# A change to a kernel

A Trainium2 kernel in raw Bass. Each change is traced through the code before it is run; then its result is given, and at the end why.

## The inputs

From the reference program:

~~~python
kernel_name = 'mk_gnn_resnorm_d1_gnn_r32_bc9e4c'
_drawn_inputs = setup_inputs
def setup_inputs(seed: int=0):
    np.random.seed(seed)
    _w = jnp.asarray
    def _rec_inputs():
        import jax
        import jax.numpy as jnp
        _gk = jax.random.key(seed)
        x = -2.02e-05 + 0.1 * jax.random.normal(jax.random.fold_in(_gk, 1), (50000, 64), jnp.float32)
        src = jax.random.randint(jax.random.fold_in(_gk, 2), (50000,), 0, 50000, jnp.int32)
        dst = jnp.minimum((50000 * jax.random.uniform(jax.random.fold_in(_gk, 3), (50000,)) ** 2.0).astype(jnp.int32), 49999)
        _o = jnp.argsort(dst, stable=True)
        src = src[_o]
        dst = dst[_o]
        edge_type_20 = jax.random.randint(jax.random.fold_in(_gk, 12), (50000,), 0, 20, jnp.int32)
        return (x, src, dst, edge_type_20)
    x, src, dst, edge_type_20 = _rec_inputs()
    def _L0_gnn_setup():
        import jax, jax.numpy as jnp
        import numpy as np
        N_ENT = 3125
        N_REL = 20
        N_EDGE = 31250
        C = 64
        N_HOPS = 2
        EPS = 1e-12
        def _agg(ent, rel, head, tail, etype, fc_w, fc_b):
            n = ent.shape[0]
            a_input = jnp.concatenate([ent[head], ent[tail]], axis=-1)
            e_input = jnp.sum((a_input @ fc_w.T + fc_b) * rel[etype], axis=-1)
            e = jax.nn.leaky_relu(e_input, negative_slope=0.2)
            m = jax.ops.segment_max(e, head, num_segments=n)
            exp_e = jnp.exp(e - m[head])
            denom = jax.ops.segment_sum(exp_e, head, num_segments=n)
            alpha = exp_e / denom[head]
            agg = jax.ops.segment_sum(ent[tail] * alpha[:, None], head, num_segments=n)
            return agg + ent
        key = jax.random.key(seed)
        k1, k2, k3, k4, k5 = jax.random.split(key, 5)
        entity_emb = jax.random.normal(k1, (N_ENT, C), dtype=jnp.float32) * 0.1
        relation_emb = jax.random.normal(k2, (N_REL, C), dtype=jnp.float32) * 0.1
        edge_index = jax.random.randint(k3, (2, N_EDGE), 0, N_ENT, dtype=jnp.int64)
        edge_type = jax.random.randint(k4, (N_EDGE,), 0, N_REL, dtype=jnp.int64)
        fc_w = jax.random.normal(k5, (C, 2 * C), dtype=jnp.float32) * (1.0 / np.sqrt(2 * C))
        fc_b = jnp.zeros((C,), dtype=jnp.float32)
        return {'entity_emb': entity_emb, 'relation_emb': relation_emb, 'edge_index': edge_index, 'edge_type': edge_type, 'fc_w': fc_w, 'fc_b': fc_b}
    _L0_gnn_all = _L0_gnn_setup()
    _L0_gnn_in = {k: v for k, v in _L0_gnn_all.items() if k in ('relation_emb', 'fc_w', 'fc_b')}
    del _L0_gnn_all
    return {'x': x, 'src': src, 'dst': dst, 'edge_type_20': edge_type_20, 'L0_gnn_relation_emb': _L0_gnn_in['relation_emb'], 'L0_gnn_fc_w': _L0_gnn_in['fc_w'], 'L0_gnn_fc_b': _L0_gnn_in['fc_b']}
def setup_inputs(seed=0):
    import zlib
    import numpy as np
    out = dict(_drawn_inputs(seed))
    spreads = {'L0_gnn_fc_b': (0.0, 0.8)}
    factors = {'L0_gnn_relation_emb': 3.756, 'L0_gnn_fc_w': 4.319}
    for name, (base, spread) in spreads.items():
        noise = np.random.default_rng([zlib.crc32(name.encode()), seed]).standard_normal(out[name].shape)
        drawn = base * np.exp(spread * noise) if base else spread * noise
        out[name] = jnp.asarray(drawn.astype(out[name].dtype))
    for name, factor in factors.items():
        out[name] = (out[name] * factor).astype(out[name].dtype)
    return out
~~~

## The kernel

This version passes the check below. Parts that the changes do not touch are left out, as marked.

~~~python
import itertools
import struct
from contextlib import ExitStack
import concourse.bass as bass
from concourse import mybir
F32, F16, I32, U32 = mybir.dt.float32, mybir.dt.float16, mybir.dt.int32, mybir.dt.uint32
ALU = mybir.AluOpType
ACT = mybir.ActivationFunctionType
AX = mybir.AxisListType
P = 128
BIG = 1.0e30
FAR = 4.0e6
# ... lines 13 to 19 left out
        self.eng, self.sem, self.base = eng, sem, 0
# ... lines 21 to 29 left out
    def __call__(self, ins, meanwhile=None):
# ... lines 31 to 35 left out
def build_gnn(nc, x, src, dst, etype, rel, fc_w, fc_b, out):
    N, C = x.shape
    E = src.shape[0]
    R = rel.shape[0]
    K = 14
    T = 2 * K * -(-max(N, E) // (P * 2 * K))
    NCH = T // K
    G = K // 2
    NPAD = P * T
    HI = NPAD // P
    CO = C + 1
    B0 = CO
    A0 = CO + R
    WT, WE = CO + R, CO + 2 * R
    full, rest = (E // T, E % T)
    PN, KN = 125, 16
    TN = N // PN
    NCN = TN // KN
# ... lines 54 to 63 left out
    rows1 = dram("rows1", [NPAD + N, WE])
    head_xs = dram("head_xs", [NPAD, C])
# ... lines 66 to 69 left out
    with ctx:
        def sb(name, shape, dt=F32):
            return ctx.enter_context(nc.sbuf_tensor(name, shape, dt))
        def pb(name, shape, dt=F32):
            return ctx.enter_context(nc.psum_tensor(name, shape, dt))
        def sem(name):
            return ctx.enter_context(nc.semaphore(name))
# ... lines 77 to 84 left out
        ident = sb("ident", [P, P])
        ident_h = sb("ident_h", [P, P], F16)
        ones = sb("ones", [P, P])
        before = sb("before", [P, P])
        lastp = sb("lastp", [P, P])
        step_p = sb("step_p", [P, P])
        after = sb("after", [P, P])
# ... lines 92 to 138 left out
        cut = sb("cut", [P, T])
        in_first = sb("in_first", [P, T])
        first_end = sb("first_end", [P, T])
# ... lines 142 to 160 left out
        rowO = carve(2, K, WE)
# ... lines 162 to 188 left out
        SM = sb("SM", [P, CO + 1, K + 1])
        S, mb = SM[:, 0:CO, :], SM[:, CO, :]
        cap = sb("cap", [P, CO + 1, K])
        capm = sb("capm", [P, K])
        part = sb("part", [P, CO + 1])
        first = sb("first", [P, CO + 1])
        ss = sb("ss", [P, K])
        rs = sb("rs", [P, K])
        mean = sb("mean", [P, K])
        rd = sb("rd", [P, K])
        done_x = sb("done_x", [P, 2, K, C])
        vT = sb("vT", [P, KN // 2 * P])
        dg = sb("dg", [P, 2, P])
        wt = sb("wt", [P, P])
# ... lines 203 to 209 stand in the diff
        first_A = counts[:, WE + C:WE + C + R]
        last_row = totals[:, 0:WE]
        earlier = starts[:, 0:P]
        not_earlier = starts[:, P:2 * P]
        KT = 4
        psR = [pb(f"psR{b}", [P, 512]) for b in range(2)]
        psT = pb("psT", [P, 4, 512])
        psP = pb("psP", [P, 2, 512])
        psM = psT[:, 3, :]
        psX = psR[0][:, 0:K]
        psC = psR[0][:, 0:HI]
# ... lines 221 to 237 left out
        s_mat = sem("small_matrix_ready")
        s_bc = sem("small_matrix_done")
# ... lines 240 to 284 left out
        s_v = sem("rows_for_projection")
# ... lines 286 to 290 left out
        s_out = sem("projections_copied")
        s_kept = sem("projections_kept")
        s_spread = sem("head_projections_spread")
        s_row = sem("edge_rows_ready")
        s_dump = [sem(f"edge_rows_stored{b}") for b in range(2)]
        s_wr = [sem(f"node_rows_written{b}") for b in range(2)]
        s_dl = sem("exponents_ready")
        s_ex = sem("exponentials_ready")
        s_sq = sem("rows_to_square")
# ... lines 300 to 305 stand in the diff
        s_sw = sem("seam_written")
        block = ctx.enter_context(nc.Block())
        NP2, NN2 = NCH // 2, NCN // 2
        NPL = NN2
        assert NCN == 2 * NPL + 1 and NCH >= NCN + 3 and NPL + 2 == NP2
        def steps(eng, body, n, at=0):
# ... lines 312 to 314 left out
        def cols(j, n=K):
            return bass.ds(j * n, n)
        node_halves = ((0, PS), (PS, PN))
        def edges_in(eng, a, n, done):
            for lo, hi in ((0, PS), (PS, full)):
                eng.dma_start(raw[lo:hi, n, :], a[lo * T:hi * T].rearrange("(p t) -> p t", t=T)).then_inc(done, 16)
            eng.dma_start(raw[full:P, n, 0:rest], a[full * T:E].rearrange("(p t) -> p t", p=1)).then_inc(done, 16)
# ... lines 322 to 338 left out
        def _(sp):
# ... lines 340 to 358 left out
            def nodes(i, static):
# ... lines 360 to 384 left out
            def node_out(j, b):
                sp.wait_ge(s_node, j + 1)
                for to, of in ((r1v, xr), (ov, xc)):
                    for lo, hi in node_halves:
                        sp.dma_start(to[lo:hi, cols(j, KN), :], of[lo:hi, b, :, :]).then_inc(s_n2[b], 16)
# ... lines 390 to 399 left out
            def dump(j, b):
                sp.wait_ge(s_out, j + 1)
                sp.sem_inc(s_turn_sp, 1)
                sp.dma_start(re[:, cols(j), :], rowO[:, b, :, :]).then_inc(s_dump[b], 16)
# ... lines 404 to 439 left out
            def heads(i, static):
                for b in range(2):
                    j = i * 2 + b
                    sp.wait_ge(s_idx, NCH + j + 1)
# ... lines 444 to 450 left out
            for b in range(2):
                sp.wait_ge(s_n2[b], NST2 * (NN2 + 1 - b))
                sp.wait_ge(s_dump[b], 16 * NP2)
                sp.wait_ge(s_xst[b], 16 * NP2)
            sp.wait_ge(s_sw, 32)
        @block.gpsimd
        def _(pool):
# ... lines 458 to 477 left out
            gp.memset(nR[:, :, :, C:CO], 1.0).then_inc(s_const, 1)
# ... lines 479 to 487 left out
            for of, to in ((iota_i[:, 0:R], iota_r), (node_i, node_f), (spot_i, spot_f), (lo_i, lo_id)):
                gp.tensor_copy(to[:, :], of[:, :]).then_inc(s_set, 1)
# ... lines 490 to 495 left out
            def gather(j, b, n, tab, to):
                for k in range(K):
                    pool.indirect_dma_start(
                        out=to[:, b, k, 0:tab.shape[1]], out_offset=None, in_=tab,
                        in_offset=bass.IndirectOffsetOnAxis(ap=gi[:, b, n, k:k + 1].bitcast(U32), axis=0),
# ... lines 501 to 504 left out
            gp.memset(rowO[:, :, :, C:CO], 1.0).then_inc(s_const, 1)
# ... lines 506 to 512 left out
            steps(pool, both, NP2)
            pool.wait_ge(s_si, 1)
            pool.indirect_dma_start(
                out=seam_row, out_offset=None, in_=rows0,
                in_offset=bass.IndirectOffsetOnAxis(ap=seam_i[:, 0:1].bitcast(U32), axis=0)).then_inc(s_sg, 16)
            for b in range(2):
                pool.wait_ge(s_dump[b], 16 * NP2)
                pool.wait_ge(s_xst[b], 16 * NP2)
            pool.wait_ge(s_si, 2)
            pool.indirect_dma_start(
# ... lines 523 to 532 stand in the diff
                gather(j, b, 1, rows1, rowT)
            def write(j, b):
                pool.wait_ge(s_row, j + 1)
                pool.sem_inc(s_turn, 1)
                for k in range(K):
                    pool.indirect_dma_start(
                        out=out, out_offset=bass.IndirectOffsetOnAxis(ap=place[:, b, k:k + 1].bitcast(U32), axis=0),
# ... lines 540 to 545 stand in the diff
                    tails(i * 2 + b + 2, b)
                    write(i * 2 + b, b)
            steps(pool, pair, NP2 - 1)
            write(NCH - 2, 0)
            write(NCH - 1, 1)
            for b in range(2):
                pool.wait_ge(s_wr[b], 16 * K * NP2)
            pool.wait_ge(s_si, 3)
            pool.indirect_dma_start(
                out=out, out_offset=bass.IndirectOffsetOnAxis(ap=seam_i[:, 4:5].bitcast(U32), axis=0),
                in_=rowO[:, 0, 0, 0:C], in_offset=None, bounds_check=N - 1, oob_is_err=False).then_inc(s_sw, 16)
            pool.wait_ge(s_sw, 32)
        @block.tensor
        def _(pe):
            te = nc.tensor
            pe.wait_ge(s_const, 18)
            def weights():
                pe.wait_ge(s_wts, 16 * 4)
                pe.wait_ge(s_set, 9)
                for n in range(2):
                    te.matmul(psM[:, n * R:(n + 1) * R], w_sb[:, 1 - n, :, :].rearrange("o n c -> o (n c)"), relT[:, :],
                              start=True, stop=True).then_inc(s_bc, 1)
                te.matmul(psM[:, 2 * R:3 * R], bias_rep[:, :], relT[:, :], start=True, stop=True).then_inc(s_bc, 1)
# ... lines 569 to 579 left out
            def products(n, parts, c, pr):
# ... lines 581 to 585 left out
                pe.sem_inc(pr, 1)
# ... lines 587 to 617 left out
            done = 0
# ... lines 619 to 630 left out
            for n in range(3):
                pe.wait_ge(s_mat, n + 1)
                te.matmul(psM[:, n * P:(n + 1) * P], ones[:, :], dg[:, n % 2, :], start=True, stop=True).then_inc(s_bc, 1)
            def project(j, b):
                pe.wait_ge(s_v, j + 1)
                pe.sem_inc(s_turn_pe, 1)
                transposes(lambda k: done_x[:, b, 2 * k:2 * k + 2, :].rearrange("p k c -> p (k c)"), G, P, 2 * C, s_tr)
                pe.wait_ge(s_trc, j + 1)
                pe.wait_ge(s_pre, NCN + 1 + j)
                products(G, P, 2 * C, s_pr)
# ... lines 641 to 649 left out
            def look(j, sums):
                pe.wait_ge(s_hot, j + 1)
                pe.sem_inc(s_turn_pe, 1)
                if isinstance(j, int) and 0 < j < 4:
                    pe.wait_ge(s_rank, j)
                for g in range(4):
                    w = min(4 * P, (K - 4 * g) * P)
                    if not (isinstance(j, int) and j == 0 and g < 2):
                        pe.wait_ge(s_took, j * 4 + g - 1)
                    for c in range(HB):
                        for n in range(2):
                            te.matmul(psR[g % 2][0:HH, 0:w], row_t[:, n, c, :], hot_lo[:, c, 4 * g * P:4 * g * P + w],
                                             start=c == 0 and n == 0, stop=c == HB - 1 and n == 1)
                    pe.drain()
                    pe.sem_inc(s_look, 1)
                pe.wait_ge(s_took, j * 4 + 4)
                pe.sem_inc(s_turn_pe, 1)
                if not (isinstance(j, int) and j < 4):
                    pe.wait_ge(s_rank, j)
                for k in range(K):
                    te.matmul(sums[:, k:k + 1], chosen[0:HH, k * P:(k + 1) * P], ones[0:HH, 0:1], start=True, stop=True)
                pe.drain()
                pe.sem_inc(s_sum, 1)
            def first_hop(i, static):
                for b in range(2):
                    count(i * 2 + b, static, 0)
                    project(i * 2 + b, b)
                    count(i * 2 + b, static, 1)
            pe.wait_ge(s_digc, 1)
            steps(pe, first_hop, NPL)
            pe.wait_ge(s_map, 1)
            te.matmul(psR[0][:, 0:HI], lastp[:, :], counts[:, :], start=True, stop=True).then_inc(s_mapd, 1)
            pe.wait_ge(s_map, 2)
# ... lines 683 to 689 stand in the diff
                pe.wait_ge(s_mat, 3 + 3 * h + 1)
                te.matmul(psM[:, 0:P], ones[:, :], dg[:, 0, :], start=True, stop=True).then_inc(s_bc, 1)
                pe.wait_ge(s_mat, 3 + 3 * h + 2)
                te.transpose(psM[:, P:2 * P], sx[:, :], ident[:, :]).then_inc(s_bc, 1)
# ... lines 694 to 705 stand in the diff
                    steps(pe, ahead, NPL)
                    look(NCH - 1, psM)
        @block.scalar
        def _(act):
            sc_ = nc.scalar
            act.wait_ge(s_clean, 1)
# ... lines 712 to 719 left out
            act.wait_ge(s_bc, 3)
            sc_.copy(V[0:C, 0:2 * R], psM[0:C, 0:2 * R]).then_inc(s_v2, 1)
            sc_.copy(V[C:P, 2 * R:4 * R], psM[C:P, 0:2 * R]).then_inc(s_v2, 1)
            sc_.copy(bias_row[:, R:2 * R], psM[:, 2 * R:3 * R]).then_inc(s_v2, 1)
            act.wait_ge(s_v2, 5)
            def bias_in():
                sc_.copy(psP[:, :, 0:KN // 2 * 2 * R].rearrange("p n (k r) -> p n k r", r=2 * R),
                         bias_row[:, :].unsqueeze(1).unsqueeze(1).to_broadcast([P, 2, KN // 2, 2 * R])).then_inc(s_pre, 1)
            bias_in()
            def copies(tr, done, out_sem, n, w, parts, link_sem, rows):
                nb = -(-n // KT)
                for t in range(nb):
                    k0, k1 = t * KT, min((t + 1) * KT, n)
                    act.wait_ge(tr, done + t + 1)
                    o = w[0:rows, k0 * P:k1 * P].rearrange("p (k q) -> p k q", q=P)[:, :, 0:parts]
                    i = psT[0:rows, t, 0:(k1 - k0) * P].rearrange("p (k q) -> p k q", q=P)[:, :, 0:parts]
                    sc_.copy(o, i).then_inc(out_sem if t == nb - 1 else link_sem, 1)
            NB, NBN = -(-G // KT), -(-KN // 2 // KT)
            def node(j):
# ... lines 739 to 741 left out
                for t in range(NBN):
                    act.wait_ge(s_ntr, j * NBN + t + 1)
                    o = vT[:, t * KT * P:(t + 1) * KT * P].rearrange("p (k q) -> p k q", q=P)[:, :, 0:PN]
                    sc_.copy(o, psT[:, t, :].rearrange("p (k q) -> p k q", q=P)[:, :, 0:PN]).then_inc(
# ... lines 746 to 749 left out
                sc_.copy(nR[0:PN, b, :, 0:C], xs[0:PN, b, :, :]).then_inc(s_act, 1)
                act.wait_ge(s_npr, j + 1)
                pr = psP[0:PN, :, 0:KN // 2 * 2 * R].rearrange("p n (k r) -> p n k r", r=2 * R)
                sc_.copy(nR[0:PN, b, :, B0:WE].rearrange("p (n k) r -> p n k r", n=2), pr).then_inc(s_nb, 1)
                act.wait_ge(s_nb, j + 1)
                bias_in()
            def node_square(j, b):
                act.wait_ge(s_cen, j + 1)
                sc_.activation(nsq[0:PN, :, :], xc[0:PN, b, :, :], ACT.Square).then_inc(s_nsq, 1)
            def node_root(j):
                act.wait_ge(s_nroot, 2 * j + 1)
                sc_.activation(ns[0:PN, 2, :], ns[0:PN, 0, :], ACT.Sqrt).then_inc(s_nrt, 1)
            def node_deviation(j):
                act.wait_ge(s_nroot, 2 * j + 2)
                sc_.activation(ns[0:PN, 3, :], ns[0:PN, 1, :], ACT.Sqrt, bias=eps[0:PN, :], scale=1.0 / C).then_inc(s_nrt, 1)
            def signs(j, static, part):
                t0, n = counted(j, static)
                s0 = t0 if static else 2 * MORE
                for k in (range(KS // 2), range(KS // 2, n - KS // 4), range(n - KS // 4, n))[part]:
# ... lines 769 to 771 left out
                    sc_.activation(sign_hi[:, (s0 + k) % KS, :], iota_h[:, :], ACT.Sign,
                                   bias=half_hi[:, bass.ds(t0 + k, 1)]).then_inc(s_sgn, 1)
            def projected(j, b):
                act.wait_ge(s_pr, j + 1)
                if not (isinstance(j, int) and j < 2):
                    act.wait_ge(s_kept, j)
                for n in range(2):
                    k0, k1 = 2 * KT * n, min(2 * KT * (n + 1), K)
                    last = sc_.copy(rowO[:, b, k0:k1, B0:WE],
                                    psP[:, n, 0:(k1 - k0) * 2 * R].rearrange("p (k r) -> p k r", r=2 * R))
                last.then_inc(s_out, 1)
                act.wait_ge(s_out, j + 1)
                bias_in()
            for n in range(NCN):
                node(n)
            for h in range(2):
                nr = 1 + h
                r0 = (0, NCH + 1)[h]
# ... lines 790 to 796 stand in the diff
                    sc_.copy(decay[:, :, 1:K + 1], ex[:, 0:1, :].to_broadcast([P, CO, K])).then_inc(s_ex, 1)
                    if h == 0:
# ... lines 799 to 804 stand in the diff
                        signs(j, static, 0)
                    for n in range(nr):
                        act.wait_ge(s_sq, r0 + j * nr + n + 1)
# ... lines 808 to 815 stand in the diff
                        node_deviation(j)
                    if columns:
                        signs(j, static, 2)
                    if h == 0:
                        if not (static and b == 0):
                            projected(j - 1, 1 - b)
                        act.wait_ge(s_v, j + 1)
                        if not static:
                            act.wait_ge(s_dump[b], 16 * i)
                        sc_.copy(rowO[:, b, :, 0:C], done_x[:, b, :, :]).then_inc(s_act, 1)
                        copies(s_tr, j * NB, s_trc, G, vT, P, s_act, 2 * C)
                def pair(i, static, chunk=chunk):
                    chunk(i * 2, 0, static, i)
                    chunk(i * 2 + 1, 1, static, i)
# ... lines 830 to 844 stand in the diff
                    sc_.activation(rs[:, 0:1], ss[:, 0:1], ACT.Sqrt).then_inc(s_rt, 1)
# ... lines 846 to 851 stand in the diff
            ve = nc.vector
            link = Link(dve, s_dve)
            def wide(a, n=K, c=C, p=P):
                return a.unsqueeze(2).to_broadcast([p, n, c])
            dve.wait_ge(s_const, 18)
            link(ve.tensor_copy(iota_h[:, :], iota_i[:, :]))
            link(ve.tensor_copy(ident_h[:, :], ident[:, :]))
# ... lines 859 to 881 left out
            def node_centre(j, b, i, kept):
                X = xr[0:PN, b, :, 0:C]
# ... lines 884 to 887 left out
                ve.scalar_tensor_tensor(xc[0:PN, b, :, :], wide(kept_m if kept else m, KN, C, PN), 1.0 / C, X,
                                        ALU.mult, ALU.subtract).then_inc(s_cen, 1)
# ... lines 890 to 905 left out
            def node_rows(j, b, kept):
# ... lines 907 to 914 left out
                ve.tensor_tensor(xc[0:PN, b, :, :], xc[0:PN, b, :, :], wide(t_, KN, C, PN), ALU.mult).then_inc(s_node, 1)
# ... lines 916 to 942 left out
            def kinds_3():
                if at["left"]:
                    step, _ = at["left"]
                    ya, yb = sides(kinds[:, :], step)
                    of = half(delta[:, :], step)
# ... lines 948 to 1009 left out
            def indices(j, b, h):
                if h == 0:
                    link(ve.tensor_copy(gi[:, b, 0, :], head_i[:, cols(j)]))
                    ve.tensor_copy(gi[:, b, 1, :], tail_i[:, cols(j)]).then_inc(s_idx, 1)
                else:
                    ve.tensor_scalar(gi[:, b, 1, :], tail_row[:, cols(j)], 4.0, None, ALU.mult).then_inc(s_idx, 1)
            def row_table():
# ... lines 1017 to 1023 left out
                ve.tensor_tensor(totals[:, 1:HI], spread[:, 1:HI], spread[:, 0:HI - 1], ALU.subtract).then_inc(s_map, 1)
# ... lines 1025 to 1040 left out
            def hots(j, b, i):
                dve.wait_ge(s_digl[b], 16 * (i + 1))
                if not (isinstance(j, int) and j == 0):
                    dve.wait_ge(s_took, j * 4)
                lows = tail_d[:, b, :, 0, :]
                for c in range(HB):
                    ve.tensor_scalar(hot_lo[:, c, :].rearrange("p (k q) -> p k q", q=P), lows, lo_id[:, c:c + 1], None, ALU.is_equal)
                ve.tensor_scalar(hot_hi[0:HH, :].rearrange("p (k q) -> p k q", q=P), tail_d[0:HH, b, :, 1, :], lo_id[0:HH, 0:1], None,
                                 ALU.is_equal).then_inc(s_hot, 1)
            def choose(j, gs):
                for g in gs:
                    of = slice(4 * g * P, min(4 * g + 4, K) * P)
                    dve.wait_ge(s_look, j * 4 + g + 1)
                    ve.tensor_tensor(chosen[0:HH, of], hot_hi[0:HH, of], psR[g % 2][0:HH, 0:of.stop - of.start],
                                     ALU.mult).then_inc(s_took, 1)
            def take_rows(j, sums):
                dve.wait_ge(s_sum, j + 1)
                ve.tensor_scalar(tail_row[:, cols(j)], sums, 1.0, None, ALU.mult).then_inc(s_rank, 1)
# ... lines 1059 to 1083 left out
            fh, lh, mF, mL = head_f[:, 0:1], head_f[:, T - 1:T], first[:, CO:CO + 1], mb[:, K:K + 1]
# ... lines 1085 to 1091 left out
            for n, a in enumerate((lh, fh, sv[:, 5:6])):
                if n == 2:
                    dve.wait_ge(s_bc, 4)
                ve.tensor_scalar(dg[:, n % 2, :], ident[:, :], a, None, ALU.mult).then_inc(s_mat, 1)
            dve.wait_ge(s_bc, 6)
            link(ve.tensor_scalar(earlier, psM[:, 0:P], fh, None, ALU.is_equal))
            link(ve.tensor_tensor(earlier, earlier, after[:, :], ALU.mult))
            link(ve.tensor_scalar(not_earlier, earlier, BIG, -BIG, ALU.mult, ALU.add))
            link(ve.tensor_scalar(wt[:, :], psM[:, P:2 * P], lh, None, ALU.is_equal))
            link(ve.tensor_tensor(wt[:, :], wt[:, :], before[:, :], ALU.mult))
            link(ve.tensor_tensor(mm[:, :], wt[:, :], psM[:, 2 * P:3 * P], ALU.mult))
            link(ve.tensor_reduce(sv[:, 9:10], mm[:, :], AX.X, ALU.max))
            for n, a in enumerate((fh, sv[:, 7:8], sv[:, 9:10], sv[:, 5:6])):
                link(ve.tensor_copy(seam_i[:, n:n + 1], a))
            ve.tensor_copy(seam_i[:, 4:5], sv[:, 8:9]).then_inc(s_si, 1)
# ... lines 1107 to 1119 stand in the diff
                ve.tensor_tensor(vv, vv, rowsH[:, :, 0:C], ALU.add).then_inc(s_sq, 1)
# ... lines 1121 to 1135 stand in the diff
                    free()
                    link(ve.tensor_reduce(mean[:, 0:K0], vv, AX.X, ALU.add))
                    link(ve.tensor_scalar(mean[:, 0:K0], mean[:, 0:K0], 1.0 / C, None, ALU.mult))
                    ve.tensor_tensor(vv, vv, wide(mean[:, 0:K0], K0), ALU.subtract).then_inc(s_sq, 1)
                    meanwhile[1]()
                    dve.wait_ge(s_sqd, root + 2)
                    link(ve.tensor_reduce(ss[:, 0:K0], sq[:, 0:K0, :], AX.X, ALU.add))
                    ve.tensor_scalar(ss[:, 0:K0], ss[:, 0:K0], 1.0 / C, 1e-5, ALU.mult, ALU.add).then_inc(s_ask, 1)
# ... lines 1144 to 1151 stand in the diff
                                 mid_end[:, cols(j)].unsqueeze(1).to_broadcast([P, R, K]), ALU.mult).then_inc(s_kept, 1)
            def spread_A(r0_, r1_):
# ... lines 1154 to 1159 stand in the diff
            link(ve.tensor_copy(kept_iota, iota_r[:, :]))
            PER = (36, 30)
            for h in range(2):
                nr, r0, e0, x0 = 1 + h, (0, NCH + 1)[h], h * (NCH + 1), h * (NCH + 1)
# ... lines 1164 to 1170 stand in the diff
                        take_rows(taking[0], psX)
                    if look:
                        hots(*look)
                    iota_, end_, rd_ = (kept_iota, kept_end, kept_rd) if kept else (iota_r, first_end, rd)
                    link(ve.tensor_tensor(typ[:, :, :], iota_[:, :].unsqueeze(1).to_broadcast([P, K, R]),
                                          wide(type_f[:, cc], K, R), ALU.is_equal))
                    if h == 0:
                        dve.wait_ge(s_gat[b], 16 * 2 * K * (i + 1))
                        link(ve.tensor_tensor(sc[:, :, :], H[:, :, A0:A0 + R], Tl[:, :, B0:B0 + R], ALU.add))
                    else:
# ... lines 1181 to 1186 stand in the diff
                        dve.wait_ge(s_gat[b], 16 * K * (2 * NP2 + i + 1))
                        dve.wait_ge(s_hl[b], 32 * (i + 1))
                        link(ve.tensor_tensor(sc[:, :, :], fa,
                                              Tl[:, :, B0:B0 + R], ALU.add))
                    link(ve.tensor_tensor(sc[:, :, :], sc[:, :, :], typ[:, :, :], ALU.mult))
                    link(ve.tensor_reduce(e1[:, :], sc[:, :, :], AX.X, ALU.add))
                    link(ve.scalar_tensor_tensor(e2[:, :], e1[:, :], 0.2, e1[:, :], ALU.mult, ALU.max))
                    link(ve.tensor_copy(mb[:, 0:1], mb[:, K:K + 1]))
                    link(ve.tensor_tensor_scan(mb[:, 1:K + 1], cut[:, cc], e2[:, :], mb[:, 0:1], ALU.add, ALU.max))
# ... lines 1196 to 1213 stand in the diff
                        link(ve.tensor_tensor(cap[:, :, :], SM[:, :, 1:K + 1], fe.unsqueeze(1).to_broadcast([P, CO + 1, K]), ALU.mult))
                        link(ve.tensor_reduce(part[:, :], cap[:, :, :], AX.X, ALU.add))
                        link(ve.tensor_tensor(first[:, :], first[:, :], part[:, :], ALU.add))
                        if nodes:
                            node_squares(j)
                        if taking and h == 1:
# ... lines 1220 to 1226 stand in the diff
                        if look:
                            choose(look[0], range(2, 3 if h == 1 else 4))
                    def free():
                        if ahead:
                            if h == 0:
# ... lines 1232 to 1238 stand in the diff
                            choose(look[0], range(3, 4))
                def pair(i, static, h=h, chunk=chunk):
                    link.enter(i, 2 * PER[h])
                    for b in range(2):
                        q = i * 2 + b + 3
                        chunk(i * 2 + b, b, static, True, i, look=(q, 1 - b, i + 1 + b) if h == 1 else None,
                              taking=(q - 1,) if h == 1 and not (static and b == 0) else None,
                              kept=h == 0)
                link.base += link.n
                steps(dve, pair, NPL)
                link.leave(NPL)
                for j in range(2 * NPL, NCH):
                    if h == 0 and j == NCN - 1:
# ... lines 1252 to 1300 stand in the diff
def kernel(**inputs):
    import numpy as _np
    import concourse.bacc as _bacc
    from concourse import mybir as _mybir
    from concourse.bass_utils import run_bass_kernel_spmd as _run
    nc = _bacc.Bacc("TRN2", target_bir_lowering=False, num_devices=1)
# ... lines 1307 to 1315 left out
~~~

## The check

Each version is built for the chip and then run in the instruction-level simulator with its race detector on. The run must end, and the outputs must be finite and agree with the reference within bounds. A version can fail by a data race, a semaphore race, a deadlock, NaN or inf, wrong values, a read of memory that it has not written, or a refusal by the build. The simulator fills memory that was never written with NaN and refuses most reads of bytes that still belong to an earlier tile. The race detector takes semaphore waits and drains, with what follows from them, as order. Queue order serves between TensorE's matmuls and transposes, except in the row-tile case below; on another engine it does not order a compute instruction's write after an earlier compute instruction's read, whatever the distance. It also counts as data races, when nothing orders them, two engines on one PSUM bank and 32-partition quadrant, reads included; two matmuls from different row tiles of one tiling mode into one bank and quadrant; and two Pool instructions in which different Q7 cores both read or both write the same 16 partitions, the cores being counted from each operand's start partition. A wait on an engine's compute instruction covers its earlier compute instructions. Most reads of SBUF or PSUM bytes last written under another tensor's name are refused, padding included.

## Change 1, to the kernel above

~~~diff
--- before.py
+++ after.py
@@ -203,7 +203,9 @@
         mm = sb("mm", [P, P])
         sx = sb("sx", [P, P])
         sxT = sb("sxT", [P, P])
-        sv = sb("sv", [P, 12])
+        sv = sb("sv", [P, 14])
+        seam_v = sb("seam_v", [P, C])
+        seam_sq = sb("seam_sq", [P, C])
         seam_i = sb("seam_i", [P, 5], I32)
         seam_row = counts[:, 0:WE]
         seam_x = counts[:, WE:WE + C]
@@ -300,6 +302,10 @@
         s_sqd = sem("rows_squared")
         s_ask = sem("roots_asked")
         s_rt = sem("roots_ready")
+        s_srow = sem("seam_rows_to_square")
+        s_ssq = sem("seam_rows_squared")
+        s_sask = sem("seam_roots_asked")
+        s_srt = sem("seam_roots_ready")
         s_sg = sem("seam_gathered")
         s_lr = sem("last_rows_gathered")
         s_si = sem("seam_index_ready")
@@ -523,10 +529,6 @@
                 out=rows1[0:NPAD, :], out_offset=bass.IndirectOffsetOnAxis(ap=seam_i[:, 1:2].bitcast(U32), axis=0),
                 in_=rowO[:, 0, 0, :], in_offset=None, bounds_check=NPAD - 1, oob_is_err=False).then_inc(s_sw, 16)
             pool.wait_ge(s_sw, 16)
-            for n, of, to, done in ((2, rows1, last_row, s_lr), (3, rows1, seam_row, s_sg), (3, head_xs, seam_x, s_sg)):
-                pool.indirect_dma_start(
-                    out=to, out_offset=None, in_=of,
-                    in_offset=bass.IndirectOffsetOnAxis(ap=seam_i[:, n:n + 1].bitcast(U32), axis=0)).then_inc(done, 16)
             def tails(j, b):
                 pool.wait_ge(s_idx, NCH + j + 1)
                 pool.sem_inc(s_turn, 1)
@@ -540,6 +542,10 @@
                         in_=rowO[:, b, k, 0:C], in_offset=None, bounds_check=N - 1, oob_is_err=False,
                     ).then_inc(s_wr[b], 16)
             tails(0, 0)
+            for n, of, to, done in ((2, rows1, last_row, s_lr), (3, rows1, seam_row, s_sg), (3, head_xs, seam_x, s_sg)):
+                pool.indirect_dma_start(
+                    out=to, out_offset=None, in_=of,
+                    in_offset=bass.IndirectOffsetOnAxis(ap=seam_i[:, n:n + 1].bitcast(U32), axis=0)).then_inc(done, 16)
             tails(1, 1)
             def pair(i, static):
                 for b in range(2):
@@ -683,7 +689,7 @@
             te.matmul(psR[1][:, 0:HI], step_p[:, :], totals[:, :], start=True, stop=True).then_inc(s_mapd, 1)
             project(NCN - 1, 0)
             pe.wait_ge(s_map, 3)
-            for n in range(3):
+            for n in range(2):
                 look(n, psX)
                 project(NCN + n, (NCN + n) % 2)
             for h in range(2):
@@ -694,12 +700,14 @@
                 pe.wait_ge(s_mat, 3 + 3 * h + 3)
                 te.matmul(psR[0][:, 0:CO], sxT[:, :], S[:, :, K], start=True, stop=True).then_inc(s_bc, 1)
                 if h == 0:
+                    project(NCH - 1, 1)
                     pe.wait_ge(s_v, NCH + 1)
                     pe.sem_inc(s_turn_pe, 1)
                     transposes(lambda k: rowO[:, 0, k, 0:C], 1, P, C, s_tr)
                     pe.wait_ge(s_trc, NCH + 1)
                     pe.wait_ge(s_pre, NCN + 1 + NCH)
                     products(1, P, C, s_pr)
+                    look(2, psM)
                     def ahead(i, static):
                         for b in range(2):
                             look(i * 2 + b + 3, psM)
@@ -790,7 +798,11 @@
                 e0, x0 = h * (NCH + 1), h * (NCH + 1)
                 if h == 0:
                     act.wait_ge(s_half, 1)
-                def chunk(j, b, static, i, nodes=h == 0, columns=h == 0, h=h, nr=nr, r0=r0, e0=e0):
+                def seam_weights(e0=e0):
+                    act.wait_ge(s_dl, e0 + NCH + 1)
+                    sc_.activation(sx[:, :], mm[:, :], ACT.Exp, bias=sv[:, 2:3]).then_inc(s_mat, 1)
+                    sc_.activation(sv[:, 4:5], sv[:, 3:4], ACT.Exp).then_inc(s_ex, 1)
+                def chunk(j, b, static, i, nodes=h == 0, columns=h == 0, h=h, nr=nr, r0=r0, e0=e0, seam=False):
                     act.wait_ge(s_dl, e0 + j + 1)
                     sc_.activation(ex[:, :, :], dl[:, :, :], ACT.Exp).then_inc(s_exp, 1)
                     act.wait_ge(s_exp, h * NCH + j + 1)
@@ -799,6 +811,8 @@
                         if not static:
                             act.wait_ge(s_xst[b], 16 * i)
                         sc_.copy(rowX[:, b, :, :], rowH[:, b, :, 0:C]).then_inc(s_xc, 1)
+                    if seam:
+                        seam_weights()
                     if nodes:
                         node_square(j, b)
                     if columns:
@@ -808,8 +822,14 @@
                         sc_.activation(sq[:, :, :], v[:, :, :], ACT.Square).then_inc(s_sqd, 1)
                         if nodes:
                             node_root(j)
+                        if seam:
+                            act.wait_ge(s_srow, 1)
+                            sc_.activation(seam_sq[:, :], seam_v[:, :], ACT.Square).then_inc(s_ssq, 1)
                         act.wait_ge(s_ask, r0 + j * nr + n + 1)
                         sc_.activation(rs[:, :], ss[:, :], ACT.Sqrt).then_inc(s_rt, 1)
+                        if seam:
+                            act.wait_ge(s_sask, 1)
+                            sc_.activation(sv[:, 12:13], sv[:, 11:12], ACT.Sqrt).then_inc(s_srt, 1)
                     if columns:
                         signs(j, static, 1)
                     if nodes:
@@ -830,15 +850,13 @@
                 steps(act, pair, NPL)
                 chunk(NCN - 1, 0, False, NPL, h == 0, False)
                 for j in range(NCN, NCH):
-                    chunk(j, j % 2, False, j // 2, False, False)
+                    chunk(j, j % 2, False, j // 2, False, False, seam=h == 0 and j == NCH - 1)
                 if h == 0:
                     projected(NCH - 1, 1)
-                act.wait_ge(s_dl, e0 + NCH + 1)
-                sc_.activation(sx[:, :], mm[:, :], ACT.Exp, bias=sv[:, 2:3]).then_inc(s_mat, 1)
-                sc_.activation(sv[:, 4:5], sv[:, 3:4], ACT.Exp).then_inc(s_ex, 1)
-                if h == 0:
                     act.wait_ge(s_dump[0], 16 * NP2)
-                for n in range(nr):
+                else:
+                    seam_weights()
+                for n in range(nr if h else 0):
                     act.wait_ge(s_sq, r0 + NCH * nr + n + 1)
                     sc_.activation(sq[:, 0:1, :], v[:, 0:1, :], ACT.Square).then_inc(s_sqd, 1)
                     act.wait_ge(s_ask, r0 + NCH * nr + n + 1)
@@ -846,6 +864,7 @@
                 if h == 0:
                     copies(s_tr, NCH * NB, s_trc, 1, vT, P, s_act, C)
                     act.wait_ge(s_pr, NCH + 1)
+                    act.wait_ge(s_kept, NCH)
                     sc_.copy(rowO[:, 0, 0, B0:WE], psP[:, 0, 0:2 * R]).then_inc(s_out, 1)
         @block.vector
         def _(dve):
@@ -1107,13 +1126,16 @@
             dve.wait_ge(s_digT, 2)
             ve.tensor_copy(digitsT[:, :, 0, :], psR[0][0:T // 4, :].rearrange("q (c p) -> q c p", p=P))
             ve.tensor_copy(digitsT[:, :, 1, :], psR[1][0:T // 4, :].rearrange("q (c p) -> q c p", p=P)).then_inc(s_digc, 1)
-            def finish_norm(K0, root, root_to):
+            def finish_norm(K0, root, root_to, between):
                 dve.wait_ge(s_sqd, root)
                 ve.tensor_reduce(ss[:, 0:K0], sq[:, 0:K0, :], AX.X, ALU.add).then_inc(s_ask, 1)
+                between()
                 dve.wait_ge(s_rt, root)
                 link(ve.tensor_scalar(rs[:, 0:K0], rs[:, 0:K0], 1e-12, None, ALU.max))
                 link(ve.reciprocal(root_to[:, 0:K0], rs[:, 0:K0]))
-            def finish(h, K0, b, rowsH, rowsX, root, pr, agg, meanwhile, free, stored=True, i=0, kept=False):
+            def nothing():
+                pass
+            def finish(h, K0, b, rowsH, rowsX, root, pr, agg, meanwhile, free, stored=True, i=0, kept=False, between=nothing):
                 vv = v[:, 0:K0, :]
                 rd_, rs_ = (kept_rd, kept_rs) if kept else (rd, rs)
                 link(ve.tensor_tensor(vv, agg, wide(rd_[:, 0:K0], K0), ALU.mult))
@@ -1121,15 +1143,12 @@
                 if h == 0:
                     free()
                 meanwhile[0]()
-                finish_norm(K0, root + 1, rs_)
+                finish_norm(K0, root + 1, rs_, between)
                 if h == 0:
                     if not stored:
                         dve.wait_ge(s_trc, pr - 2)
-                    to = rowO[:, 0, 0:1, 0:C] if K0 == 1 else done_x[:, b, :, :]
-                    ve.tensor_tensor(to, vv, wide(rs_[:, 0:K0], K0), ALU.mult).then_inc(s_v, 1)
+                    ve.tensor_tensor(done_x[:, b, :, :], vv, wide(rs_[:, 0:K0], K0), ALU.mult).then_inc(s_v, 1)
                     meanwhile[1]()
-                    if K0 == 1:
-                        dve.wait_ge(s_out, pr)
                 else:
                     link(ve.tensor_tensor(vv, vv, wide(rs[:, 0:K0], K0), ALU.mult))
                     link(ve.tensor_tensor(vv, vv, rowsX, ALU.add))
@@ -1144,8 +1163,6 @@
                     dve.wait_ge(s_rt, root + 2)
                     link(ve.reciprocal(rs[:, 0:K0], rs[:, 0:K0]))
                     link(ve.tensor_tensor(rowO[:, b, 0:K0, 0:C], vv, wide(rs[:, 0:K0], K0), ALU.mult))
-            def nothing():
-                pass
             def keep_A(j, b):
                 dve.wait_ge(s_out, j + 1)
                 ve.tensor_tensor(AE[:, :, cols(j)], rowO[:, b, :, A0:A0 + R].rearrange("p k r -> p r k"),
@@ -1154,6 +1171,43 @@
                 for r_ in range(r0_, r1_):
                     ve.tensor_tensor_scan(AE[:, r_, ::-1], not_end[:, ::-1], AE[:, r_, ::-1], 0.0,
                                           ALU.mult, ALU.add).then_inc(s_spread, 1)
+            def seam_max():
+                ve.tensor_scalar(dg[:, 0, :], ident[:, :], mL, None, ALU.mult).then_inc(s_mat, 1)
+            def seam_first(fe):
+                link(ve.tensor_tensor(capm[:, :], mb[:, 1:K + 1], fe, ALU.mult))
+                link(ve.tensor_reduce(sv[:, 10:11], capm[:, :], AX.X, ALU.add))
+                link(ve.tensor_tensor(sv[:, 10:11], sv[:, 10:11], mF, ALU.add))
+            def seam_weights(h, mF_):
+                dve.wait_ge(s_bc, 6 + 3 * h + 1)
+                link(ve.tensor_tensor(mm[:, :], earlier, psM[:, 0:P], ALU.mult))
+                link(ve.tensor_tensor(mm[:, :], mm[:, :], not_earlier, ALU.add))
+                link(ve.tensor_reduce(sv[:, 2:3], mm[:, :], AX.X, ALU.max))
+                link(ve.tensor_tensor(sv[:, 2:3], sv[:, 2:3], mF_, ALU.max))
+                link(ve.tensor_tensor(sv[:, 3:4], mF_, sv[:, 2:3], ALU.subtract))
+                ve.tensor_scalar(sv[:, 2:3], sv[:, 2:3], -1.0, None, ALU.mult).then_inc(s_dl, 1)
+            def seam_turned(h):
+                dve.wait_ge(s_bc, 6 + 3 * h + 2)
+                ve.tensor_copy(sxT[:, :], psM[:, P:2 * P]).then_inc(s_mat, 1)
+            def seam_sum(h, x0, rd_):
+                dve.wait_ge(s_ex, x0 + NCH + 1)
+                link(ve.tensor_scalar(first[:, 0:CO], first[:, 0:CO], sv[:, 4:5], None, ALU.mult))
+                dve.wait_ge(s_bc, 6 + 3 * h + 3)
+                link(ve.tensor_tensor(first[:, 0:CO], first[:, 0:CO], psR[0][:, 0:CO], ALU.add))
+                link(ve.tensor_scalar(first[:, C:CO], first[:, C:CO], 1e-30, None, ALU.max))
+                link(ve.reciprocal(rd_, first[:, C:CO]))
+                dve.wait_ge(s_sg, 16 + 32 * h)
+            def seam_row_0():
+                link(ve.tensor_scalar(seam_v[:, :], first[:, 0:C], sv[:, 13:14], None, ALU.mult))
+                ve.tensor_tensor(seam_v[:, :], seam_v[:, :], seam_row[:, 0:C], ALU.add).then_inc(s_srow, 1)
+            def seam_root():
+                dve.wait_ge(s_ssq, 1)
+                ve.tensor_reduce(sv[:, 11:12], seam_sq[:, :], AX.X, ALU.add).then_inc(s_sask, 1)
+            def seam_norm():
+                dve.wait_ge(s_srt, 1)
+                link(ve.tensor_scalar(sv[:, 12:13], sv[:, 12:13], 1e-12, None, ALU.max))
+                link(ve.reciprocal(sv[:, 12:13], sv[:, 12:13]))
+                dve.wait_ge(s_dump[0], 16 * NP2)
+                ve.tensor_scalar(rowO[:, 0, 0, 0:C], seam_v[:, :], sv[:, 12:13], None, ALU.mult).then_inc(s_v, 1)
             dve.sem_inc(s_kept, 1)
             dve.wait_ge(s_digc, 1)
             link(ve.tensor_copy(kept_end, first_end[:, :]))
@@ -1164,7 +1218,7 @@
                 link(ve.memset(mb, -BIG))
                 link(ve.memset(S[:, :, :], 0.0))
                 link(ve.memset(first[:, :], 0.0))
-                def chunk(j, b, static, ahead, i, nodes=h == 0, look=None, taking=None, kept=False, h=h, nr=nr, r0=r0, e0=e0, x0=x0):
+                def chunk(j, b, static, ahead, i, nodes=h == 0, look=None, taking=None, kept=False, seam=False, h=h, nr=nr, r0=r0, e0=e0, x0=x0):
                     cc = cols(j)
                     H, Tl = rowH[:, b, :, :], rowT[:, b, :, :]
                     if taking and h == 0:
@@ -1181,6 +1235,8 @@
                         fa, la = (cap[:, n * R:(n + 1) * R, :].rearrange("p r k -> p k r") for n in range(2))
                         last_A = last_row[:, A0:A0 + R]
                         link(ve.tensor_tensor(fa, first_A.unsqueeze(1).to_broadcast([P, K, R]), wide(in_first[:, cc], K, R), ALU.mult))
+                        if static and b == 0:
+                            dve.wait_ge(s_lr, 16)
                         link(ve.tensor_tensor(la, last_A.unsqueeze(1).to_broadcast([P, K, R]), wide(in_last[:, cc], K, R), ALU.mult))
                         link(ve.tensor_tensor(fa, fa, la, ALU.add))
                         link(ve.tensor_tensor(fa, fa, AE[:, :, cc].rearrange("p r k -> p k r"), ALU.add))
@@ -1196,18 +1252,25 @@
                     link(ve.tensor_tensor(dl[:, 0, :], mb[:, 0:K], mb[:, 1:K + 1], ALU.subtract))
                     link(ve.tensor_tensor(dl[:, 0, :], dl[:, 0, :], cut[:, cc], ALU.add))
                     ve.tensor_tensor(dl[:, 1, :], e2[:, :], mb[:, 1:K + 1], ALU.subtract).then_inc(s_dl, 1)
+                    if seam:
+                        seam_max()
+                        seam_first(first_end[:, cc])
                     if nodes:
                         node_centre(j, b, i, kept)
                     link(ve.tensor_copy(XI[:, :, 0], S[:, :, K]))
                     dve.wait_ge(s_ex, x0 + j + 1)
                     link(ve.tensor_tensor(XI[:, :, 1:K + 1], Tl[:, :, 0:CO].rearrange("p k c -> p c k"),
                                           ex[:, 1:2, :].to_broadcast([P, CO, K]), ALU.mult))
+                    if seam:
+                        seam_weights(h, sv[:, 10:11])
                     link(ve.tensor_tensor_scan(S[:, :, :].rearrange("p c k -> p (c k)"), decay[:, :, :].rearrange("p c k -> p (c k)"),
                                                XI[:, :, :].rearrange("p c k -> p (c k)"), 0.0, ALU.mult, ALU.add))
                     link(ve.reciprocal(rd_[:, :], S[:, C, 1:K + 1]))
                     if h == 1 and not (static and i == 0):
                         dve.wait_ge(s_wr[b], 16 * K * i)
                     def capture():
+                        if seam:
+                            seam_turned(h)
                         if h == 0 and not static:
                             keep_A(j - 2, b)
                         fe = end_[:, cc]
@@ -1220,7 +1283,12 @@
                             take_rows(taking[0], psM[:, 0:K])
                         if look:
                             choose(look[0], range(2))
+                        if seam:
+                            seam_sum(h, x0, sv[:, 13:14])
+                            seam_row_0()
                     def rest():
+                        if seam:
+                            seam_norm()
                         if nodes:
                             node_scales(j)
                             node_rows(j, b, kept)
@@ -1232,7 +1300,7 @@
                                 dve.wait_ge(s_xc, j + 1)
                             indices(j + 2, b, h)
                     finish(h, K, b, H, rowX[:, b, :, :], r0 + j * nr, j + 1, S[:, 0:C, 1:K + 1].rearrange("p c k -> p k c"), (capture, rest), free,
-                           static and i == 0, i, kept)
+                           static and i == 0, i, kept, seam_root if seam else nothing)
                     if h == 1:
                         ve.tensor_copy(place[:, b, :], write_f[:, cc]).then_inc(s_row, 1)
                         if look:
@@ -1252,49 +1320,33 @@
                         row_table()
                         dve.wait_ge(s_map, 3)
                     q = j - NCN if h == 0 else j + 3
-                    chunk(j, j % 2, False, j + 2 < NCH, j // 2, h == 0 and j < NCN, (q, q % 2, q // 2) if 0 <= q < NCH else None,
-                          (q - 1,) if 1 <= q <= NCH else None)
-                ve.tensor_scalar(dg[:, 0, :], ident[:, :], mL, None, ALU.mult).then_inc(s_mat, 1)
-                dve.wait_ge(s_bc, 6 + 3 * h + 1)
-                if h == 0:
-                    keep_A(NCH - 2, 0)
-                    take_rows(2, psX)
-                    keep_A(NCH - 1, 1)
-                link(ve.tensor_tensor(mm[:, :], earlier, psM[:, 0:P], ALU.mult))
-                link(ve.tensor_tensor(mm[:, :], mm[:, :], not_earlier, ALU.add))
-                link(ve.tensor_reduce(sv[:, 2:3], mm[:, :], AX.X, ALU.max))
-                link(ve.tensor_tensor(sv[:, 2:3], sv[:, 2:3], mF, ALU.max))
-                link(ve.tensor_tensor(sv[:, 3:4], mF, sv[:, 2:3], ALU.subtract))
-                ve.tensor_scalar(sv[:, 2:3], sv[:, 2:3], -1.0, None, ALU.mult).then_inc(s_dl, 1)
-                if h == 0:
-                    dve.wait_ge(s_kept, NCH + 1)
-                    spread_A(0, 2)
-                dve.wait_ge(s_bc, 6 + 3 * h + 2)
-                ve.tensor_copy(sxT[:, :], psM[:, P:2 * P]).then_inc(s_mat, 1)
-                if h == 0:
-                    spread_A(2, 3)
-                dve.wait_ge(s_ex, x0 + NCH + 1)
-                link(ve.tensor_scalar(first[:, 0:CO], first[:, 0:CO], sv[:, 4:5], None, ALU.mult))
-                dve.wait_ge(s_bc, 6 + 3 * h + 3)
-                link(ve.tensor_tensor(first[:, 0:CO], first[:, 0:CO], psR[0][:, 0:CO], ALU.add))
-                link(ve.tensor_scalar(first[:, C:CO], first[:, C:CO], 1e-30, None, ALU.max))
-                link(ve.reciprocal(rd[:, 0:1], first[:, C:CO]))
-                dve.wait_ge(s_sg, 16 + 32 * h)
-                if h == 0:
-                    dve.wait_ge(s_dump[0], 16 * NP2)
-                else:
+                    chunk(j, j % 2, False, j + 2 < NCH, j // 2, h == 0 and j < NCN,
+                          (q, q % 2, q // 2) if 0 <= q < NCH and not (h == 0 and j == NCH - 1) else None,
+                          (q - 1,) if 1 <= q <= NCH else None, seam=h == 0 and j == NCH - 1)
+                if h == 1:
+                    seam_max()
+                    seam_weights(h, mF)
+                    seam_turned(h)
+                    seam_sum(h, x0, rd[:, 0:1])
                     dve.wait_ge(s_wr[0], 16 * K * NP2)
-                finish(h, 1, 0, seam_row.unsqueeze(1), seam_x.unsqueeze(1), r0 + NCH * nr, NCH + 1, first[:, 0:C].unsqueeze(1),
-                       ((lambda: spread_A(3, 5), lambda: spread_A(5, 8)) if h == 0 else (nothing, nothing)), nothing)
-                if h == 1:
+                    finish(h, 1, 0, seam_row.unsqueeze(1), seam_x.unsqueeze(1), r0 + NCH * nr, NCH + 1, first[:, 0:C].unsqueeze(1),
+                           (nothing, nothing), nothing)
                     ve.tensor_copy(capm[:, 0:1], rs[:, 0:1]).then_inc(s_si, 1)
                     break
+                indices(0, 0, 1)
+                indices(1, 1, 1)
+                keep_A(NCH - 2, 0)
+                hots(2, 0, 1)
+                keep_A(NCH - 1, 1)
                 dve.wait_ge(s_out, NCH + 1)
                 ve.tensor_copy(first_A, rowO[:, 0, 0, A0:A0 + R]).then_inc(s_si, 1)
-                indices(0, 0, 1)
-                indices(1, 1, 1)
-                spread_A(8, R)
-                dve.wait_ge(s_lr, 16)
+                choose(2, range(2))
+                dve.wait_ge(s_kept, NCH + 1)
+                spread_A(0, 4)
+                choose(2, range(2, 4))
+                spread_A(4, 10)
+                take_rows(2, psM[:, 0:K])
+                spread_A(10, R)
                 dve.wait_ge(s_spread, R)
                 dve.wait_ge(s_si, 2)
 _INS = ['x', 'src', 'dst', 'edge_type_20', 'L0_gnn_relation_emb', 'L0_gnn_fc_w', 'L0_gnn_fc_b']
~~~

### Trace

1. Hunks in order, without judgement.
- `sv` widens to 14 columns; `seam_v` and `seam_sq` [P, 64] are new.
- Four new semaphores: `s_srow`, `s_ssq`, `s_sask`, `s_srt`.
- Pool: the three gathers into `last_row`, `seam_row`, `seam_x` move behind `tails(0, 0)`.
- PE: `look(2)` and `project(27)` leave the three-trip loop. `project(NCH - 1, 1)` now follows the seam matmuls, and `look(2, psM)` follows the seam products.
- ACT: `seam_weights` becomes a function, called inside chunk 27 of hop 0. A square and a root for the seam are added there on the new semaphores. The old seam loop becomes `range(nr if h else 0)`. A wait on `s_kept` is added.
- DVE: `finish_norm` gets `between`. The K0 == 1 branch for h == 0 goes. The seam is split into `seam_max` to `seam_norm`, run inside chunk 27 of hop 0. The `s_lr` wait moves into hop 1's first chunk. The tail of hop 0 is reordered.

2. Sizes. T = 28·14 = 392, NCH = 28, NCN = 25, NPL = 12, NP2 = 14, R = 20, CO = 65, WE = 105. Hop 0 runs chunks 0..27; its last chunk carries the seam. Growth is 8 + 256 + 256 bytes a partition, small.

3. Can chunk 27 start the seam without a cycle? PE has finished `look(1)` and `project(26)`, which need only ACT's chunk 26 (`s_trc` 27, `s_pre` 52). It then waits `s_mat` 4. DVE's `seam_max` gives 4, and the matmul gives `s_bc` 7. DVE waits `s_ex` 28, which ACT posts with the `decay` copy before its own wait on `s_dl` 29. DVE's `seam_weights` then posts `s_dl` 29; ACT writes `sx` (`s_mat` 5) and `sv[:, 4:5]` (`s_ex` 29). PE's transpose gives `s_bc` 8, `seam_turned` gives `s_mat` 6, and the last matmul gives `s_bc` 9, which `seam_sum` awaits. No engine waits on a later instruction of its own here.

4. Values: does `sv[:, 10:11]` stand for `mF`? `seam_first` adds the sum of `mb*first_end` for chunk 27 to the old `mF`; the capture later adds the same to `first[:, CO]`. They agree, and every new `sv` column is written before it is read.

5. PSUM: `look(1)` sums into `psX` in `psR[0]`; the seam matmul writes `psR[0]`. `take_rows(1, psX)` runs at the top of chunk 27, and PE's wait on `s_mat` 6 from a later DVE instruction covers that read. `look(2)` writes `psR[0]` again only after `s_hot` 3, which follows `seam_sum`'s read. Its sums go to `psM`, whose seam readers lie before `s_mat` 6. `project` uses two of `psT`'s banks, not bank 3.

6. The root handshake in chunk 27. ACT: square (`s_sqd` 28), wait `s_srow` 1, square, wait `s_ask` 28, root, wait `s_sask` 1, root. DVE: `s_sq` 28, then capture with `s_srow`, then wait `s_sqd` 28, `s_ask`, `between` gives `s_sask`, wait `s_rt` 28. Orders match. `seam_norm` waits `s_dump[0]` 224; dump 26 needs `s_out` 27 from `projected(26)`, which ACT runs after the roots without needing `s_v` 29. SP's surrounding lines are left out.

7. Tail of hop 0. PE's `project(27)` has `s_v` 28 and `s_pre` 53; the seam transpose has `s_v` 29, products `s_pre` 54. ACT's seam copy waits `s_kept` 28, reached by `keep_A(26)` (one `sem_inc` plus 27), which DVE issues before waiting `s_out` 29. `hots(2, 0, 1)` waits `s_took` 8, present. `choose(2, ...)` waits `s_look` 9, from a PE `look(2)` behind products that `s_out` 29 already required. `s_rank` 3 then frees `look(3)`. This order holds.

8. Which waits went with the removed blocks? The old hop-0 seam ran `finish(h, 1, 0, ...)`, which posted one `s_sq` and one `s_ask`, while ACT's loop `for n in range(nr)` posted one `s_sqd` and one `s_rt`. The old totals at the end of hop 0 were therefore 28 + 1 = 29 each. Does hop 1 still count on 29?

9. In the new code, hop 0 posts `s_sq` once in each of 28 `finish` calls; `seam_row_0` posts `s_srow` instead, `seam_root` posts `s_sask`, and ACT posts `s_ssq` and `s_srt`. So `s_sq`, `s_sqd`, `s_ask`, `s_rt` each stand at 28.

10. The bases for hop 1: ACT has `r0 = (0, NCH + 1)[h]`, on a printed line outside the hunks, giving 29. DVE has `nr, r0, e0, x0 = 1 + h, (0, NCH + 1)[h], ...`, also unchanged, giving 29. `e0` and `x0` rightly stay 29, because `seam_weights` still posts `s_dl` and `s_ex`; `r0` has lost its extra count.

11. Hop 1, chunk 0, nr = 2. DVE's `finish` posts `s_sq` → 29 through `ve.tensor_tensor(vv, vv, rowsH[:, :, 0:C], ALU.add).then_inc(s_sq, 1)`, runs capture, then `finish_norm` with root = 29 waits `s_sqd` ≥ 30. ACT waits `s_sq` ≥ r0 + 0 + 0 + 1 = 30 before its square. `s_sq` can reach 30 only with the mean subtraction, which follows `finish_norm` on DVE. `s_sqd` stands at 28 and moves only after ACT's wait. Each waits on the other for ever.

12. Could an unseen increment supply the missing one? The passing code's hop 0 waits `s_sq` ≥ j + 1 from r0 = 0, and hop 1 from 29 after 28 chunks plus one seam, so the printed increments account for the counts exactly. The diff adds no `sem_inc` on any of the four.

13. Remaining places. The moved `s_lr` wait stands before `last_A` is read in chunk 0, and Pool issues that gather after `tails(0, 0)`, which needs only `s_idx` 29. The early `indices(0, 0, 1)` and `indices(1, 1, 1)` read `tail_row` columns written in chunks 26 and 27, and the earlier gathers from `gi` were awaited through `s_gat`. What SP does after `s_idx` 29 is left out. The link counts per pair are unchanged.

14. Weighing: the hop-0 seam reads hold up on the printed lines. The stale base `r0` is met on every schedule at hop 1's first chunk, with ACT and DVE blocked on `s_sq` 30 and `s_sqd` 30, and PE, Pool and SP then starving behind them. The forecast is a hang.

Verdict before the run: it deadlocks (chance of passing: 3 in 100).

### Result

The version deadlocked.

~~~text
DeadlockException: Deadlock detected!
simulate(): machine quiescent with 29 timeline(s) still parked — deadlock:
  core 0 I-3003: parked on SemWait { wait: SyncWait { sync_type: semaphore, id: 142, ant_name: Some("tail_groups_taken"), wait_mode: sem_ge_imm, wait_value: Some(16), wait_reg: None }, receive_overhead_ns: 12 }
  core 0 I-4409: parked on SemWait { wait: SyncWait { sync_type: semaphore, id: 183, ant_name: Some("rows_to_square"), wait_mode: sem_ge_imm, wait_value: Some(30), wait_reg: None }, receive_overhead_ns: 8 }
  core 0 I-7344: parked on SemWait { wait: SyncWait { sync_type: semaphore, id: 184, ant_name: Some("rows_squared"), wait_mode: sem_ge_imm, wait_value: Some(30), wait_reg: None }, receive_overhead_ns: 7 }
[cut]
~~~

## Trying a fix

Steps 8 to 11 found this: `rows_to_square` and `rows_squared` are the `s_sq` and `s_sqd` waits for 30, raised from the stale `r0` 29 over counts of 28. `tail_groups_taken` at 16 is PE's `look(3)` starving. The message is cut. `r0` must be 28 on both engines.

~~~diff
--- before.py
+++ after.py
@@ -795,5 +795,5 @@
             for h in range(2):
                 nr = 1 + h
-                r0 = (0, NCH + 1)[h]
+                r0 = (0, NCH)[h]
                 e0, x0 = h * (NCH + 1), h * (NCH + 1)
                 if h == 0:
@@ -1215,5 +1215,5 @@
             PER = (36, 30)
             for h in range(2):
-                nr, r0, e0, x0 = 1 + h, (0, NCH + 1)[h], h * (NCH + 1), h * (NCH + 1)
+                nr, r0, e0, x0 = 1 + h, (0, NCH)[h], h * (NCH + 1), h * (NCH + 1)
                 link(ve.memset(mb, -BIG))
                 link(ve.memset(S[:, :, :], 0.0))
~~~

With base 28, hop 1's first square waits `s_sq` 29, which DVE posts before its own wait on `s_sqd` 29; the root pair and the hop-1 seam follow the same base. `e0` and `x0` stay 29, as the seam still posts `s_dl` and `s_ex`. No space or link count changes. The risk is a fault hidden in hop 1, such as SP's loads released by the earlier `indices`, whose lines are left out. Chance of passing: 85 in 100.

The patched version passed the check.

The run confirms that base 28 on both engines ends the deadlock, and that no second fault stopped this run, including in SP's loads, where the forecast guessed at left-out lines. It does not test either hunk alone, and the patched version was not run on a chip. The patch cures the fault: it corrects two counts, adds no wait and gives up no part of the change.

## Why change 1 failed

A semaphore wait for at least a count is met only if that many posts can come before it. A base above the posts that the previous hop made hangs where, as here, the missing post comes only after the wait; a base below them lets the waits pass early. In this handshake the base is therefore the number of posts really made. Before the change the seam's own round supplied the 29th post that `NCH + 1` assumed. A chip would hang too (not run): the Trainium skill's page on debugging hangs names unsatisfiable semaphore waits as a cause.

The trace in hindsight. The forecast was right, by the true cause. Steps 8 to 11 decided it, and they hold: they counted the posts first and only then ran hop 1's first chunk against the unchanged base.

Step 13 rests partly on left-out lines: that `static` marks hop 1's first trip lies in the body of `steps`, and what SP does after `s_idx` 29 is not printed. The deadlock showed that the run got past hop 0's rearranged seam, as steps 3, 6 and 7 argued, but said nothing on the output values. The patched version's pass settles values and races for the whole kernel under the check, the moved `s_lr` wait and the early `indices` included.

To carry over. When a change moves one round of a counted handshake onto new semaphores, recount the old semaphores' totals and check every later wait whose base, here `r0` on both engines, included that round.
